# A change to a kernel

A Trainium2 kernel in raw Bass. Each change is traced through the code before it is run; then its result is given, and at the end why.

## The inputs

From the reference program:

~~~python
kernel_name = 'mk_cond_resid_d1_seqx_r4_d7d879'
_drawn_inputs = setup_inputs
def setup_inputs(seed: int=0):
    np.random.seed(seed)
    _w = jnp.asarray
    def _rec_inputs():
        import jax
        import jax.numpy as jnp
        _rk = jax.random.key(seed)
        x = -0.0005207 + 1.001 * jax.random.normal(jax.random.fold_in(_rk, 1), (16, 256, 256), jnp.float32)
        _lenS = 256 - jax.random.randint(jax.random.fold_in(_rk, 7), (16,), 0, max(1, 256 // 4) + 1, jnp.int32)
        _lenS2 = 256 - jax.random.randint(jax.random.fold_in(_rk, 8), (16,), 0, max(1, 256 // 4) + 1, jnp.int32)
        fside_Bx8_0 = jax.random.uniform(jax.random.fold_in(_rk, 11), (16, 8), jnp.float32, 0.0, 0.556406)
        condB_sharedgateprob = jax.random.uniform(jax.random.fold_in(_rk, 12), (16,), jnp.float32, 0.0, 0.794948)
        return (x, fside_Bx8_0, condB_sharedgateprob)
    x, fside_Bx8_0, condB_sharedgateprob = _rec_inputs()
    def _L0_cond_setup():
        import jax, jax.numpy as jnp
        import numpy as np
        E, B, S, D, F = (8, 2, 256, 256, 1024)
        key = jax.random.key(seed)
        ks = jax.random.split(key, 9)
        sc_d = 1.0 / np.sqrt(D)
        sc_f = 1.0 / np.sqrt(F)
        hidden_states = jax.random.normal(ks[0], (B, S, D), dtype=jnp.float32)
        gating_probs = jax.nn.softmax(jax.random.normal(ks[1], (B, E), dtype=jnp.float32), axis=-1)
        shared_gate_prob = jax.nn.sigmoid(jax.random.normal(ks[2], (B, 1), dtype=jnp.float32))
        Wg = jax.random.normal(ks[3], (E, D, F), dtype=jnp.float32) * sc_d
        Wu = jax.random.normal(ks[4], (E, D, F), dtype=jnp.float32) * sc_d
        Wd = jax.random.normal(ks[5], (E, F, D), dtype=jnp.float32) * sc_f
        Sg = jax.random.normal(ks[6], (D, F), dtype=jnp.float32) * sc_d
        Su = jax.random.normal(ks[7], (D, F), dtype=jnp.float32) * sc_d
        Sd = jax.random.normal(ks[8], (F, D), dtype=jnp.float32) * sc_f
        return {'hidden_states': hidden_states, 'gating_probs': gating_probs, 'shared_gate_prob': shared_gate_prob, 'Wg': Wg, 'Wu': Wu, 'Wd': Wd, 'Sg': Sg, 'Su': Su, 'Sd': Sd}
    _L0_cond_all = _L0_cond_setup()
    _L0_cond_in = {k: v for k, v in _L0_cond_all.items() if k in ('Wg', 'Wu', 'Wd', 'Sg', 'Su', 'Sd')}
    del _L0_cond_all
    return {'x': x, 'fside_Bx8_0': fside_Bx8_0, 'condB_sharedgateprob': condB_sharedgateprob, 'L0_cond_Wg': _L0_cond_in['Wg'], 'L0_cond_Wu': _L0_cond_in['Wu'], 'L0_cond_Wd': _L0_cond_in['Wd'], 'L0_cond_Sg': _L0_cond_in['Sg'], 'L0_cond_Su': _L0_cond_in['Su'], 'L0_cond_Sd': _L0_cond_in['Sd']}
def setup_inputs(seed=0):
    import zlib
    import numpy as np
    out = dict(_drawn_inputs(seed))
    spreads = {}
    factors = {}
    for name, (base, spread) in spreads.items():
        noise = np.random.default_rng([zlib.crc32(name.encode()), seed]).standard_normal(out[name].shape)
        drawn = base * np.exp(spread * noise) if base else spread * noise
        out[name] = jnp.asarray(drawn.astype(out[name].dtype))
    for name, factor in factors.items():
        out[name] = (out[name] * factor).astype(out[name].dtype)
    return out
~~~

## The kernel

This version passes the check below. Lines that stand in the diff are not repeated here, as marked.

~~~python
from contextlib import ExitStack
import concourse.bass as bass
from concourse import mybir
F32 = mybir.dt.float32
F32R = mybir.dt.float32r
ALU = mybir.AluOpType
# ... lines 7 to 324 stand in the diff
                nc.vector.tensor_copy(coef[:, ROUTED * BATCH :], shared_sb[:]).then_inc(coef_steps, 1)
                dve.wait_ge(coef_steps, 2)
# ... lines 327 to 373 stand in the diff
    from concourse.bass_utils import run_bass_kernel_spmd
    batch, seq, d = x.shape
    routed, _, f = L0_cond_Wg.shape
    tiles, dc, chunks = batch * seq // TOKENS, d // P, f // P
    xT = np.ascontiguousarray(np.asarray(x).reshape(tiles, TOKENS, dc, P).transpose(0, 3, 2, 1))
    def up(a):
        return a.reshape(-1, dc, P, chunks, P).transpose(0, 3, 2, 1, 4).reshape(-1, chunks, P, d)
    def down(a):
        return a.reshape(-1, chunks, P, d)
    w = np.concatenate(
        [
            np.concatenate([up(np.asarray(g)), up(np.asarray(u)), down(np.asarray(dn))], axis=3)
            for g, u, dn in ((L0_cond_Wg, L0_cond_Wu, L0_cond_Wd), (L0_cond_Sg, L0_cond_Su, L0_cond_Sd))
        ]
    )
    arrays = {
        "xT": xT,
        "w": np.ascontiguousarray(w),
        "probs": np.ascontiguousarray(fside_Bx8_0),
        "shared_gate": np.ascontiguousarray(condB_sharedgateprob),
    }
    nc = bacc.Bacc("TRN2", target_bir_lowering=False, num_devices=1)
    args = [nc.dram_tensor(n, a.shape, mybir.dt.from_np(a.dtype), kind="ExternalInput").ap() for n, a in arrays.items()]
    out = nc.dram_tensor("outT", xT.shape, F32, kind="ExternalOutput").ap()
    moe_kernel(nc, *args, out)
    r = run_bass_kernel_spmd(nc, [arrays], core_ids=[0])
    got = r.results[0]["outT"]
    return np.ascontiguousarray(got.transpose(0, 3, 2, 1)).reshape(batch, seq, d)
~~~

## The check

Each version is built for the chip and then run in the instruction-level simulator with its race detector on. The run must end, and the outputs must be finite and agree with the reference within bounds. A version can fail by a data race, a semaphore race, a deadlock, NaN or inf, wrong values, a read of memory that it has not written, or a refusal by the build. The simulator fills memory that was never written with NaN and refuses most reads of bytes that still belong to an earlier tile. The race detector takes semaphore waits and drains, with what follows from them, as order. Queue order serves between TensorE's matmuls and transposes, except in the row-tile case below; on another engine it does not order a compute instruction's write after an earlier compute instruction's read, whatever the distance. It also counts as data races, when nothing orders them, two engines on one PSUM bank and 32-partition quadrant, reads included; two matmuls from different row tiles of one tiling mode into one bank and quadrant; and two Pool instructions in which different Q7 cores both read or both write the same 16 partitions, the cores being counted from each operand's start partition. A wait on an engine's compute instruction covers its earlier compute instructions. Most reads of SBUF or PSUM bytes last written under another tensor's name are refused, padding included.

## Change 1, to the kernel above

~~~diff
--- before.py
+++ after.py
@@ -7,318 +7,402 @@
 ACT = mybir.ActivationFunctionType
 P = 128
 TOKENS = 512
-S_BUFS = 2
-H_BUFS = 4
+SLOTS = 4
+AHEAD = 2
+A11, A12, S3, A22, D0, D1, S1, S2, S4 = range(9)
+A21 = S3
+FORMS = 9
+RAW_FORMS = 6
+B11, T1, B21, T2, B22, T3, T4 = range(7)
+X_FORMS = 7
 def moe_kernel(nc, xT, w, probs, shared_gate, out):
     TILES, _, DC, _ = xT.shape
     EXPERTS, CHUNKS, _, W_COLS = w.shape
     BATCH, ROUTED = probs.shape
-    D = DC * P
     HALVES = BATCH // TILES
     SEQ = TOKENS // HALVES
-    assert EXPERTS == ROUTED + 1 and W_COLS == 3 * D and TILES % 2 == 0 and HALVES * TILES == BATCH
-    UNITS = TILES * CHUNKS
-    PAIRS = (TILES - 2) // 2
-    FREED = 2
-    LEAD = 3
-    GATE = slice(0, D)
-    REST = slice(D, 3 * D)
+    GROUPS = TILES // 2
+    PER = EXPERTS * CHUNKS
+    LAST = GROUPS * PER - 1
+    assert EXPERTS == ROUTED + 1 and W_COLS == RAW_FORMS * P and DC == 2 and TILES % 2 == 0
+    assert CHUNKS == 8 and HALVES * TILES == BATCH
     with ExitStack() as ctx:
         def sb(name, shape, dt=F32):
             return ctx.enter_context(nc.sbuf_tensor(name, shape, dt))
         def sem(name):
             return ctx.enter_context(nc.semaphore(name))
         acc = sb("acc", [P, TILES, DC, TOKENS])
-        x_hi = sb("x_hi", [P, TILES, DC, TOKENS], F32R)
-        x_lo = sb("x_lo", [P, TILES, DC, TOKENS], F32R)
-        w_raw = sb("w_raw", [P, CHUNKS, W_COLS])
-        w_hi = sb("w_hi", [P, CHUNKS, W_COLS], F32R)
-        w_lo = sb("w_lo", [P, CHUNKS, W_COLS], F32R)
-        silu = sb("silu", [P, S_BUFS, TOKENS])
-        h = sb("h", [P, S_BUFS, TOKENS])
-        h_hi = sb("h_hi", [P, H_BUFS, TOKENS], F32R)
-        h_lo = sb("h_lo", [P, H_BUFS, TOKENS], F32R)
+        x_sum = sb("x_sum", [P, 4, TOKENS])
+        x_hi = sb("x_hi", [P, 2, X_FORMS, TOKENS], F32R)
+        x_lo = sb("x_lo", [P, 2, X_FORMS, TOKENS], F32R)
+        w_raw = sb("w_raw", [P, SLOTS, FORMS * P])
+        w_hi = sb("w_hi", [P, SLOTS, FORMS * P], F32R)
+        w_lo = sb("w_lo", [P, SLOTS, FORMS * P], F32R)
+        tap_p1 = sb("tap_p1", [P, TOKENS])
+        tap_p5 = sb("tap_p5", [P, TOKENS])
+        tap_u2 = sb("tap_u2", [P, TOKENS])
+        gate = sb("gate", [P, 2, TOKENS])
+        up1 = sb("up1", [P, TOKENS])
+        silu = sb("silu", [P, 2, TOKENS])
+        h = sb("h", [P, 2, TOKENS])
+        h_hi = sb("h_hi", [P, 2, TOKENS], F32R)
+        h_lo = sb("h_lo", [P, 2, TOKENS], F32R)
         probs_sb = sb("probs_sb", [P, BATCH, ROUTED])
         shared_sb = sb("shared_sb", [P, BATCH])
         routed_part = sb("routed_part", [P, BATCH])
         coef = sb("coef", [P, EXPERTS * BATCH])
         warm = sb("warm", [P, 1])
-        gate_ps = ctx.enter_context(nc.psum_tensor("gate_ps", [P, 2, TOKENS], F32))
-        up_ps = ctx.enter_context(nc.psum_tensor("up_ps", [P, 2, TOKENS], F32))
+        chain_ps = ctx.enter_context(nc.psum_tensor("chain_ps", [P, 2, TOKENS], F32))
+        p2_ps = ctx.enter_context(nc.psum_tensor("p2_ps", [P, TOKENS], F32))
+        p53_ps = ctx.enter_context(nc.psum_tensor("p53_ps", [P, TOKENS], F32))
         down_ps = ctx.enter_context(nc.psum_tensor("down_ps", [P, 2, DC, TOKENS], F32))
-        w0_gate_loaded = sem("w0_gate_loaded")
-        x0_loaded = [sem(f"x0_loaded{c}") for c in range(DC)]
-        w_loaded = [sem(f"w_loaded{k}") for k in range(CHUNKS)]
-        x_loaded = [sem(f"x_loaded{t}") for t in range(1, TILES)]
+        x_loaded = [[sem(f"x_loaded{t}{c}") for c in range(DC)] for t in range(2)]
+        pair_loaded = [sem(f"pair{g}_loaded") for g in range(1, GROUPS)]
+        w_loaded = [sem(f"w_loaded{s}") for s in range(SLOTS)]
         gates_loaded = sem("gates_loaded")
         stored = sem("stored")
+        w_sums = sem("w_sums")
         w_hi_done = sem("w_hi_done")
-        w_split = sem("w_split")
-        w0_gate_hi_done = sem("w0_gate_hi_done")
-        w0_gate_split = sem("w0_gate_split")
-        x0_hi_done = [sem(f"x0_hi_done{c}") for c in range(DC)]
-        x0_split = sem("x0_split")
+        w_lo_done = sem("w_lo_done")
+        x_sums = sem("x_sums")
         x_hi_done = sem("x_hi_done")
-        x_split = sem("x_split")
-        gate_done = sem("gate_done")
-        up_done = sem("up_done")
-        down_done = sem("down_done")
-        silu_done = sem("silu_done")
-        prod_done = sem("prod_done")
-        h_hi_done = sem("h_hi_done")
-        h_split = sem("h_split")
-        tile_added = sem("tile_added")
-        last_sums = sem("last_sums")
-        last_added = sem("last_added")
+        x_lo_done = sem("x_lo_done")
+        p1_done = sem("p1_done")
+        p2_done = sem("p2_done")
+        p3_done = sem("p3_done")
+        p4_done = sem("p4_done")
+        p5_done = sem("p5_done")
+        p6_done = sem("p6_done")
+        p7_done = sem("p7_done")
+        down_done = [sem(f"down{t}_done") for t in range(2)]
+        p1_tapped = sem("p1_tapped")
+        p5_tapped = sem("p5_tapped")
+        u2_tapped = sem("u2_tapped")
+        silu_done = [sem(f"silu{t}_done") for t in range(2)]
+        h_hi_done = [sem(f"h{t}_hi_done") for t in range(2)]
+        gate0_done = sem("gate0_done")
+        gate1_done = sem("gate1_done")
+        up1_done = sem("up1_done")
+        h0_done = sem("h0_done")
+        h1_done = sem("h1_done")
+        h_lo_done = [sem(f"h{t}_lo_done") for t in range(2)]
+        added = [sem(f"added{t}") for t in range(2)]
         coef_steps = sem("coef_steps")
         warm_set = sem("warm_set")
         warmed = sem("warmed")
         block = ctx.enter_context(nc.Block())
+        def after(engine, signal, count):
+            if not isinstance(count, int) or count > 0:
+                engine.wait_ge(signal, count)
         @block.sync
         def _(sp):
             def load_weights(e, k):
-                sp.dma_start(w_raw[:, k, :], w[e, k]).then_inc(w_loaded[k], 16)
-            def load_tokens(t):
-                sp.dma_start(acc[:, t], xT[t]).then_inc(x_loaded[t - 1], 16)
-            sp.dma_start(acc[:, 0, 0, :], xT[0, :, 0, :]).then_inc(x0_loaded[0], 16)
-            sp.dma_start(w_raw[:, 0, GATE], w[0, 0, :, GATE]).then_inc(w0_gate_loaded, 16)
-            for c in range(1, DC):
-                sp.dma_start(acc[:, 0, c, :], xT[0, :, c, :]).then_inc(x0_loaded[c], 16)
-            sp.dma_start(w_raw[:, 0, REST], w[0, 0, :, REST]).then_inc(w_loaded[0], 16)
-            for k in range(1, CHUNKS):
+                sp.dma_start(w_raw[:, k % SLOTS, 0 : RAW_FORMS * P], w[e, k]).then_inc(w_loaded[k % SLOTS], 16)
+            def store(g):
+                for t in range(2):
+                    sp.wait_ge(added[t], g + 1)
+                    sp.dma_start(out[2 * g + t], acc[:, 2 * g + t]).then_inc(stored, 16)
+            def load_x(t, c):
+                sp.dma_start(acc[:, t, c, :], xT[t, :, c, :]).then_inc(x_loaded[t][c], 16)
+            load_x(0, 0)
+            load_weights(0, 0)
+            load_x(1, 0)
+            load_x(0, 1)
+            load_x(1, 1)
+            for k in range(1, SLOTS):
                 load_weights(0, k)
-            for t in range(1, TILES):
-                load_tokens(t)
-            with sp.Fori(1, EXPERTS) as e:
-                for k in range(CHUNKS):
-                    sp.wait_ge(w_split, (e - 1) * CHUNKS + k + 1)
-                    sp.dma_start(
-                        w_raw[:, k, :], w[bass.ds(e, 1), k, :, :].rearrange("a p c -> (a p) c")
-                    ).then_inc(w_loaded[k], 16)
-            with sp.Fori(0, TILES - 1) as t:
-                sp.wait_ge(tile_added, (EXPERTS - 1) * TILES + 1 + t)
-                sp.dma_start(
-                    out[bass.ds(t, 1)].rearrange("a p c n -> (a p) c n"),
-                    acc[:, bass.ds(t, 1)].rearrange("p a c n -> p (a c) n"),
-                ).then_inc(stored, 16)
-            for c in range(DC):
-                sp.wait_ge(last_added, c + 1)
-                sp.dma_start(out[TILES - 1, :, c, :], acc[:, TILES - 1, c, :]).then_inc(stored, 16)
-            sp.wait_ge(stored, 16 * (TILES - 1 + DC))
+            for t in range(2, TILES):
+                sp.dma_start(acc[:, t], xT[t]).then_inc(pair_loaded[t // 2 - 1], 16)
+            for g in range(GROUPS):
+                for k in range(SLOTS if g == 0 else 0, CHUNKS):
+                    sp.wait_ge(w_lo_done, g * PER + k - SLOTS + 1)
+                    load_weights(0, k)
+                if g > 0:
+                    store(g - 1)
+                with sp.Fori(1, EXPERTS) as e:
+                    for k in range(CHUNKS):
+                        sp.wait_ge(w_lo_done, g * PER + e * CHUNKS + k - SLOTS + 1)
+                        sp.dma_start(
+                            w_raw[:, k % SLOTS, 0 : RAW_FORMS * P],
+                            w[bass.ds(e, 1), k, :, :].rearrange("a p c -> (a p) c"),
+                        ).then_inc(w_loaded[k % SLOTS], 16)
+            store(GROUPS - 1)
+            sp.wait_ge(stored, 16 * TILES)
         @block.gpsimd
         def _(pool):
+            def cols(first, last):
+                return slice(first * P, (last + 1) * P)
+            def weight_sums(n, s):
+                raw = w_raw[:, s]
+                def step(dst, a, b, op):
+                    nc.gpsimd.tensor_tensor(raw[:, cols(dst, dst)], raw[:, cols(a, a)], raw[:, cols(b, b)], op).then_inc(
+                        w_sums, 1
+                    )
+                step(S1, A21, A22, ALU.add)
+                step(S3, A11, A21, ALU.subtract)
+                pool.wait_ge(w_sums, 4 * n + 1)
+                step(S2, S1, A11, ALU.subtract)
+                pool.wait_ge(w_sums, 4 * n + 3)
+                step(S4, A12, S2, ALU.subtract)
+            def weight_lo(n, s):
+                pool.wait_ge(w_hi_done, n + 1)
+                for part in range(3):
+                    c = cols(3 * part, 3 * part + 2)
+                    ins = nc.gpsimd.tensor_tensor(
+                        w_lo[:, s, c], w_raw[:, s, c], w_hi[:, s, c].bitcast(F32), ALU.subtract
+                    )
+                ins.then_inc(w_lo_done, 1)
+            def x_source(g, form):
+                t, c = {B11: (0, 0), B21: (0, 1), B22: (1, 1)}[form]
+                return acc[:, 2 * g + t, c, :]
+            def x_form(g, form):
+                x = [[acc[:, 2 * g + t, c, :] for t in range(2)] for c in range(DC)]
+                if form == T1:
+                    nc.gpsimd.tensor_tensor(x_sum[:, 0], x[0][1], x[0][0], ALU.subtract).then_inc(x_sums, 1)
+                elif form == T2:
+                    pool.wait_ge(x_sums, 4 * g + 1)
+                    nc.gpsimd.tensor_tensor(x_sum[:, 1], x[1][1], x_sum[:, 0], ALU.subtract).then_inc(x_sums, 1)
+                elif form == T3:
+                    nc.gpsimd.tensor_tensor(x_sum[:, 2], x[1][1], x[0][1], ALU.subtract).then_inc(x_sums, 1)
+                elif form == T4:
+                    pool.wait_ge(x_sums, 4 * g + 2)
+                    nc.gpsimd.tensor_tensor(x_sum[:, 3], x[1][0], x_sum[:, 1], ALU.subtract).then_inc(x_sums, 1)
+            def x_form_lo(g, form):
+                src = {T1: 0, T2: 1, T3: 2, T4: 3}.get(form)
+                full = x_source(g, form) if src is None else x_sum[:, src]
+                pool.wait_ge(x_hi_done, X_FORMS * g + form + 1)
+                nc.gpsimd.tensor_tensor(
+                    x_lo[:, g % 2, form], full, x_hi[:, g % 2, form].bitcast(F32), ALU.subtract
+                ).then_inc(x_lo_done, 1)
+            def w_arrived(n, s, uses):
+                pool.wait_ge(w_loaded[s], 16 * uses)
             pool.dma_start(probs_sb[:], probs.partition_broadcast(P)).then_inc(gates_loaded, 16)
             pool.dma_start(shared_sb[:], shared_gate.partition_broadcast(P)).then_inc(gates_loaded, 16)
-            for t in range(1, TILES):
-                pool.wait_ge(x_loaded[t - 1], 16)
-                nc.gpsimd.tensor_copy(x_hi[:, t], acc[:, t]).then_inc(x_hi_done, 1)
-                pool.wait_ge(x_hi_done, t)
-                nc.gpsimd.tensor_tensor(
-                    x_lo[:, t], acc[:, t], x_hi[:, t].bitcast(F32), ALU.subtract
-                ).then_inc(x_split, 1)
+            w_arrived(0, 0, 1)
+            weight_sums(0, 0)
+            for g in range(GROUPS):
+                def steady(e, k, form=None):
+                    n = g * PER + e * CHUNKS + k
+                    s = (k + 1) % SLOTS
+                    if not isinstance(n, int) or n < LAST:
+                        w_arrived(n + 1, s, g * PER // SLOTS + e * (CHUNKS // SLOTS) + (k + 1) // SLOTS + 1)
+                        weight_sums(n + 1, s)
+                    if form is not None:
+                        x_form(g + 1, form)
+                    weight_lo(n, k % SLOTS)
+                    if form is not None:
+                        x_form_lo(g + 1, form)
+                if g + 1 < GROUPS:
+                    pool.wait_ge(pair_loaded[g], 32)
+                for k in range(CHUNKS):
+                    steady(0, k, form=k if k < X_FORMS and g + 1 < GROUPS else None)
+                last_group = g == GROUPS - 1
+                with pool.Fori(1, EXPERTS - 1 if last_group else EXPERTS) as e:
+                    for k in range(CHUNKS):
+                        steady(e, k)
+                if last_group:
+                    for k in range(CHUNKS):
+                        steady(EXPERTS - 1, k)
         @block.tensor
         def _(pe):
-            def product(out_ps, k, cols, moving_hi, moving_lo, start, stop):
-                nc.tensor.matmul(out_ps, w_hi[:, k, cols], moving_hi, start=start, stop=False)
-                nc.tensor.matmul(out_ps, w_hi[:, k, cols], moving_lo, start=False, stop=False)
-                return nc.tensor.matmul(out_ps, w_lo[:, k, cols], moving_hi, start=False, stop=stop)
-            def tile_x(t):
-                if isinstance(t, int):
-                    return [(x_hi[:, t, c, :], x_lo[:, t, c, :]) for c in range(DC)]
-                return [
-                    tuple(x[:, bass.ds(t, 1), c, :].rearrange("p a n -> p (a n)") for x in (x_hi, x_lo))
-                    for c in range(DC)
-                ]
-            def first_gate():
-                g = gate_ps[:, 0, :]
+            def product(bank, s, form, hi, lo, start, stop, goes_on=False):
+                c = slice(form * P, (form + 1) * P)
+                on = dict(skip_group_check=goes_on)
+                nc.tensor.matmul(bank, w_hi[:, s, c], hi, start=start, stop=False, **on)
+                nc.tensor.matmul(bank, w_hi[:, s, c], lo, start=False, stop=False, **on)
+                return nc.tensor.matmul(bank, w_lo[:, s, c], hi, start=False, stop=stop, **on)
+            def down(g, k, t, start, stop):
                 for c in range(DC):
-                    cols = slice(c * P, (c + 1) * P)
-                    if c == 0:
-                        pe.wait_ge(w0_gate_hi_done, 1)
-                    pe.wait_ge(x0_hi_done[c], 1)
-                    nc.tensor.matmul(g, w_hi[:, 0, cols], x_hi[:, 0, c, :], start=(c == 0), stop=False)
-                    pe.wait_ge(x0_split, c + 1)
-                    nc.tensor.matmul(g, w_hi[:, 0, cols], x_lo[:, 0, c, :], start=False, stop=False)
-                pe.wait_ge(w0_gate_split, 1)
-                for c in range(DC):
-                    cols = slice(c * P, (c + 1) * P)
-                    last = nc.tensor.matmul(g, w_lo[:, 0, cols], x_hi[:, 0, c, :], start=False, stop=(c == DC - 1))
-                last.then_inc(gate_done, 1)
-            def gate_up(e, T, k, x, wait_banks=True, only_up=False):
-                pe.wait_ge(w_split, e * CHUNKS + k + 1)
-                sides = ((gate_ps, 0, gate_done, silu_done), (up_ps, D, up_done, prod_done))
-                for ps, column0, done, used in sides[1:] if only_up else sides:
-                    if wait_banks:
-                        pe.wait_ge(used, T * CHUNKS + k - 1)
-                    for c in range(DC):
-                        cols = slice(column0 + c * P, column0 + (c + 1) * P)
-                        last = product(ps[:, k % 2, :], k, cols, *x[c], start=(c == 0), stop=(c == DC - 1))
-                    last.then_inc(done, 1)
-            def down(T, k, parity, very_last=False):
-                pe.wait_ge(h_split, T * CHUNKS + k + 1)
-                for c in range(DC):
-                    cols = slice(2 * D + c * P, 2 * D + (c + 1) * P)
                     last = product(
-                        down_ps[:, parity, c, :], k, cols, h_hi[:, k % H_BUFS, :], h_lo[:, k % H_BUFS, :],
-                        start=(k == 0), stop=(k == CHUNKS - 1),
+                        down_ps[:, t, c, :], k % SLOTS, D0 + c, h_hi[:, t, :], h_lo[:, t, :], start, stop
                     )
-                    if very_last and c < DC - 1:
-                        last.then_inc(last_sums, 1)
-                last.then_inc(down_done, 1)
-            def tile(e, T, parity, x, following, wait_x=None, wait_added=True, next_expert=None):
+                last.then_inc(down_done[t], 1)
+            def unit(g, e, k, first=False):
+                n = g * PER + e * CHUNKS + k
+                s = k % SLOTS
+                chain = chain_ps[:, k % 2, :]
+                def x(form):
+                    if first:
+                        pe.wait_ge(x_lo_done, X_FORMS * g + form + 1)
+                    return x_hi[:, g % 2, form, :], x_lo[:, g % 2, form, :]
+                before = (g, k - 1) if k > 0 or not first else (g - 1, CHUNKS - 1)
+                opens = e == 0 and k == 1 if isinstance(e, int) else False
+                closes = first
+                pe.wait_ge(w_lo_done, n + 1)
+                after(pe, h0_done, n - 1)
+                product(chain, s, A11, *x(B11), start=True, stop=True).then_inc(p1_done, 1)
+                after(pe, gate1_done, n)
+                product(p53_ps[:], s, S1, *x(T1), start=True, stop=True).then_inc(p5_done, 1)
+                after(pe, gate0_done, n)
+                product(p2_ps[:], s, A12, *x(B21), start=True, stop=True).then_inc(p2_done, 1)
+                pe.wait_ge(p1_tapped, n + 1)
+                product(chain, s, S2, *x(T2), start=False, stop=True, goes_on=True).then_inc(p6_done, 1)
+                if not isinstance(n, int) or n > 0:
+                    pe.wait_ge(h_lo_done[1], n)
+                    if opens and g > 0:
+                        pe.wait_ge(added[1], g)
+                    down(before[0], (k - 1) % CHUNKS, 1, start=opens, stop=closes)
+                pe.wait_ge(p5_tapped, n + 1)
+                product(p53_ps[:], s, S4, *x(B22), start=False, stop=True, goes_on=True).then_inc(p3_done, 1)
+                pe.wait_ge(u2_tapped, n + 1)
+                product(chain, s, S3, *x(T3), start=False, stop=True, goes_on=True).then_inc(p7_done, 1)
+                if not isinstance(n, int) or n > 0:
+                    pe.wait_ge(h_lo_done[0], n)
+                    if opens and g > 0:
+                        pe.wait_ge(added[0], g)
+                    down(before[0], (k - 1) % CHUNKS, 0, start=opens, stop=closes)
+                pe.wait_ge(up1_done, n + 1)
+                product(chain, s, A22, *x(T4), start=False, stop=True, goes_on=True).then_inc(p4_done, 1)
+            for g in range(GROUPS):
                 for k in range(CHUNKS):
-                    down(T, k, parity)
-                    if k < CHUNKS - 2:
-                        gate_up(e, T, k + 2, x)
-                        continue
-                    if k == CHUNKS - 2 and wait_x is not None:
-                        pe.wait_ge(x_split, wait_x)
-                    if k == CHUNKS - 2 and wait_added:
-                        pe.wait_ge(tile_added, T)
-                    gate_up(e if next_expert is None else next_expert, T + 1, k + 2 - CHUNKS, following)
-            def last_tile(e, T, parity, x):
-                for k in range(CHUNKS):
-                    if k == CHUNKS - 3:
-                        gate_up(e, T, CHUNKS - 1, x)
-                    down(T, k, parity, very_last=(k == CHUNKS - 1))
-                    if k < CHUNKS - 3:
-                        gate_up(e, T, k + 2, x)
-            def pairs_of(e):
-                with pe.Fori(0, PAIRS) as q:
-                    t = 2 * q + 1
-                    T = e * TILES + t
-                    xs = [tile_x(t), tile_x(t + 1), tile_x(t + 2)]
-                    tile(e, T, 1, xs[0], xs[1], wait_x=t + 1)
-                    tile(e, T + 1, 0, xs[1], xs[2], wait_x=t + 2)
-            last_t = TILES - 1
-            first_gate()
-            gate_up(0, 0, 0, tile_x(0), wait_banks=False, only_up=True)
-            gate_up(0, 0, 1, tile_x(0), wait_banks=False)
-            tile(0, 0, 0, tile_x(0), tile_x(1), wait_x=1, wait_added=False)
-            with pe.Fori(0, EXPERTS - 1) as e:
-                pairs_of(e)
-                tile(e, e * TILES + last_t, 1, tile_x(last_t), tile_x(0), next_expert=e + 1)
-                tile(e + 1, (e + 1) * TILES, 0, tile_x(0), tile_x(1))
-            pairs_of(EXPERTS - 1)
-            last_tile(EXPERTS - 1, (EXPERTS - 1) * TILES + last_t, 1, tile_x(last_t))
+                    unit(g, 0, k, first=(k == 0))
+                with pe.Fori(1, EXPERTS) as e:
+                    for k in range(CHUNKS):
+                        unit(g, e, k)
+            for t in (1, 0):
+                pe.wait_ge(h_lo_done[t], LAST + 1)
+                down(GROUPS - 1, CHUNKS - 1, t, start=False, stop=True)
         @block.scalar
         def _(act):
-            def split_weights(e, k, down_unit=None):
-                act.wait_ge(w_loaded[k], (e + 1) * 16)
-                if down_unit is not None:
-                    act.wait_ge(down_done, down_unit + 1)
-                nc.scalar.copy(w_hi[:, k, :], w_raw[:, k, :]).then_inc(w_hi_done, 1)
-            def unit(T, k, first=False):
-                n = T * CHUNKS + k
-                act.wait_ge(gate_done, n + 1)
-                if not (first and k < S_BUFS):
-                    act.wait_ge(prod_done, n + 1 - S_BUFS)
-                nc.scalar.activation(silu[:, k % S_BUFS, :], gate_ps[:, k % 2, :], ACT.Silu).then_inc(silu_done, 1)
-                act.wait_ge(prod_done, n + 1)
-                if not (first and k < H_BUFS):
-                    act.wait_ge(down_done, n + 1 - H_BUFS)
-                nc.scalar.copy(h_hi[:, k % H_BUFS, :], h[:, k % S_BUFS, :]).then_inc(h_hi_done, 1)
-            def tile(T, first=False, splits=None):
-                for k in range(CHUNKS):
-                    unit(T, k, first)
-                    if splits is not None:
-                        splits(k)
-            def first_splits(k):
-                if k + LEAD < CHUNKS:
-                    split_weights(0, k + LEAD)
-            def late_splits(e, T_last):
-                def at(k):
-                    c = k + CHUNKS - FREED
-                    if c < CHUNKS:
-                        split_weights(e, c, T_last * CHUNKS + c)
-                return at
-            def early_splits(e, T_last):
-                def at(k):
-                    c = k - FREED
-                    if c >= 0:
-                        split_weights(e, c, T_last * CHUNKS + c)
-                return at
-            def pairs_of(e):
-                with act.Fori(0, PAIRS) as q:
-                    T = e * TILES + 2 * q + 1
-                    tile(T)
-                    tile(T + 1)
-            last_t = TILES - 1
+            def weight_hi(n, s):
+                act.wait_ge(w_sums, 4 * (n + 1))
+                after(act, down_done[0], n - SLOTS + 1)
+                nc.scalar.copy(w_hi[:, s, :], w_raw[:, s, :]).then_inc(w_hi_done, 1)
+            def x_form_hi(g, form):
+                src = {T1: 0, T2: 1, T3: 2, T4: 3}.get(form)
+                if src is None:
+                    t, c = {B11: (0, 0), B21: (0, 1), B22: (1, 1)}[form]
+                    full = acc[:, 2 * g + t, c, :]
+                    if g == 0:
+                        act.wait_ge(x_loaded[t][c], 16)
+                    else:
+                        act.wait_ge(pair_loaded[g - 1], 32)
+                else:
+                    full = x_sum[:, src]
+                    act.wait_ge(x_sums, 4 * g + src + 1)
+                after(act, p4_done, (g - 1) * PER)
+                nc.scalar.copy(x_hi[:, g % 2, form], full).then_inc(x_hi_done, 1)
+            def h_hi_of(t, n, done):
+                act.wait_ge(done, n + 1)
+                after(act, down_done[t], n)
+                nc.scalar.copy(h_hi[:, t], h[:, t]).then_inc(h_hi_done[t], 1)
+            def unit(g, e, k, form=None):
+                n = g * PER + e * CHUNKS + k
+                first = isinstance(n, int) and n == 0
+                act.wait_ge(p1_done, n + 1)
+                after(act, gate0_done, n)
+                nc.scalar.copy(tap_p1[:], chain_ps[:, k % 2, :]).then_inc(p1_tapped, 1)
+                act.wait_ge(p5_done, n + 1)
+                after(act, up1_done, n)
+                nc.scalar.copy(tap_p5[:], p53_ps[:]).then_inc(p5_tapped, 1)
+                if not first:
+                    h_hi_of(0, n - 1, h0_done)
+                act.wait_ge(p6_done, n + 1)
+                after(act, gate1_done, n)
+                nc.scalar.copy(tap_u2[:], chain_ps[:, k % 2, :]).then_inc(u2_tapped, 1)
+                act.wait_ge(gate0_done, n + 1)
+                after(act, h0_done, n)
+                nc.scalar.activation(silu[:, 0], gate[:, 0], ACT.Silu).then_inc(silu_done[0], 1)
+                if not isinstance(n, int) or n + AHEAD <= LAST:
+                    weight_hi(n + AHEAD, (k + AHEAD) % SLOTS)
+                if form is not None:
+                    x_form_hi(g + 1, form)
+                act.wait_ge(gate1_done, n + 1)
+                after(act, h1_done, n)
+                nc.scalar.activation(silu[:, 1], gate[:, 1], ACT.Silu).then_inc(silu_done[1], 1)
+                h_hi_of(1, n, h1_done)
             act.wait_ge(warm_set, 1)
             nc.scalar.activation(warm[:], warm[:], ACT.Silu).then_inc(warmed, 1)
-            act.wait_ge(w0_gate_loaded, 16)
-            nc.scalar.copy(w_hi[:, 0, GATE], w_raw[:, 0, GATE]).then_inc(w0_gate_hi_done, 1)
-            for c in range(1, DC):
-                act.wait_ge(x0_loaded[c], 16)
-                nc.scalar.copy(x_hi[:, 0, c, :], acc[:, 0, c, :]).then_inc(x0_hi_done[c], 1)
-            act.wait_ge(w_loaded[0], 16)
-            nc.scalar.copy(w_hi[:, 0, REST], w_raw[:, 0, REST]).then_inc(w_hi_done, 1)
-            for k in range(1, LEAD):
-                split_weights(0, k)
-            tile(0, first=True, splits=first_splits)
-            with act.Fori(0, EXPERTS - 1) as e:
-                pairs_of(e)
-                T_last = e * TILES + last_t
-                tile(T_last, splits=early_splits(e + 1, T_last))
-                tile(T_last + 1, splits=late_splits(e + 1, T_last))
-            pairs_of(EXPERTS - 1)
-            tile((EXPERTS - 1) * TILES + last_t)
+            x_form_hi(0, B11)
+            weight_hi(0, 0)
+            for form in range(1, X_FORMS):
+                x_form_hi(0, form)
+            weight_hi(1, 1)
+            for g in range(GROUPS):
+                for k in range(CHUNKS):
+                    unit(g, 0, k, form=k if k < X_FORMS and g + 1 < GROUPS else None)
+                last_group = g == GROUPS - 1
+                with act.Fori(1, EXPERTS - 1 if last_group else EXPERTS) as e:
+                    for k in range(CHUNKS):
+                        unit(g, e, k)
+                if last_group:
+                    for k in range(CHUNKS):
+                        unit(g, EXPERTS - 1, k)
+            h_hi_of(0, LAST, h0_done)
         @block.vector
         def _(dve):
-            def split_weights(e, k):
-                dve.wait_ge(w_hi_done, e * CHUNKS + k + 1)
-                nc.vector.tensor_tensor(
-                    w_lo[:, k, :], w_raw[:, k, :], w_hi[:, k, :].bitcast(F32), ALU.subtract
-                ).then_inc(w_split, 1)
-            def add_tile(T, t, parity, half):
-                if half == 0:
-                    dve.wait_ge(down_done, (T + 1) * CHUNKS)
-                s = slice(half * SEQ, (half + 1) * SEQ)
-                if isinstance(t, int):
-                    a = acc[:, t, :, s]
+            def coef_of(g, e, t, half):
+                c = e * BATCH + (2 * g + t) * HALVES + half
+                return coef[:, c : c + 1] if isinstance(c, int) else coef[:, bass.ds(c, 1)]
+            def half_of(half):
+                return slice(half * SEQ, (half + 1) * SEQ)
+            def h0(g, e, k, n):
+                dve.wait_ge(p4_done, n + 1)
+                dve.wait_ge(silu_done[0], n + 1)
+                after(dve, h_hi_done[0], n)
+                after(dve, h_lo_done[0], n)
+                for half in range(HALVES):
+                    s = half_of(half)
+                    ins = nc.vector.scalar_tensor_tensor(
+                        h[:, 0, s], silu[:, 0, s], coef_of(g, e, 0, half), chain_ps[:, k % 2, s], ALU.mult, ALU.mult
+                    )
+                ins.then_inc(h0_done, 1)
+            def h1(g, e, n):
+                dve.wait_ge(silu_done[1], n + 1)
+                dve.wait_ge(up1_done, n + 1)
+                after(dve, h_lo_done[1], n)
+                for half in range(HALVES):
+                    s = half_of(half)
+                    ins = nc.vector.scalar_tensor_tensor(
+                        h[:, 1, s], silu[:, 1, s], coef_of(g, e, 1, half), up1[:, s], ALU.mult, ALU.mult
+                    )
+                ins.then_inc(h1_done, 1)
+            def h_lo_of(t, n):
+                dve.wait_ge(h_hi_done[t], n + 1)
+                after(dve, down_done[t], n)
+                nc.vector.tensor_tensor(h_lo[:, t], h[:, t], h_hi[:, t].bitcast(F32), ALU.subtract).then_inc(
+                    h_lo_done[t], 1
+                )
+            def gate0(n):
+                dve.wait_ge(p2_done, n + 1)
+                dve.wait_ge(p1_tapped, n + 1)
+                after(dve, silu_done[0], n)
+                nc.vector.tensor_tensor(gate[:, 0], tap_p1[:], p2_ps[:], ALU.add).then_inc(gate0_done, 1)
+            def gate1(n):
+                dve.wait_ge(p3_done, n + 1)
+                dve.wait_ge(u2_tapped, n + 1)
+                after(dve, silu_done[1], n)
+                nc.vector.tensor_tensor(gate[:, 1], tap_u2[:], p53_ps[:], ALU.add).then_inc(gate1_done, 1)
+            def up_of_1(n, k):
+                dve.wait_ge(p7_done, n + 1)
+                dve.wait_ge(p5_tapped, n + 1)
+                after(dve, h1_done, n)
+                nc.vector.tensor_tensor(up1[:], tap_p5[:], chain_ps[:, k % 2, :], ALU.add).then_inc(up1_done, 1)
+            def add(g, t, n):
+                dve.wait_ge(down_done[t], n + 1)
+                a = acc[:, 2 * g + t]
+                nc.vector.tensor_tensor(a, down_ps[:, t], a, ALU.add).then_inc(added[t], 1)
+            def unit(g, e, k):
+                n = g * PER + e * CHUNKS + k
+                if isinstance(e, int) and e == 0 and k == 0:
+                    before = (g - 1, EXPERTS - 1, CHUNKS - 1)
+                elif k == 0:
+                    before = (g, e - 1, CHUNKS - 1)
                 else:
-                    a = acc[:, bass.ds(t, 1), :, s].rearrange("p a c n -> p (a c) n")
-                c = T * HALVES + half
-                c = coef[:, c : c + 1] if isinstance(c, int) else coef[:, bass.ds(c, 1)]
-                ins = nc.vector.scalar_tensor_tensor(a, down_ps[:, parity, :, s], c, a, ALU.mult, ALU.add)
-                if half == HALVES - 1:
-                    ins.then_inc(tile_added, 1)
-            def unit(T, k, first=False, between=None):
-                n = T * CHUNKS + k
-                dve.wait_ge(up_done, n + 1)
-                dve.wait_ge(silu_done, n + 1)
-                if not (first and k < S_BUFS):
-                    dve.wait_ge(h_split, n + 1 - S_BUFS)
-                nc.vector.tensor_tensor(
-                    h[:, k % S_BUFS, :], silu[:, k % S_BUFS, :], up_ps[:, k % 2, :], ALU.mult
-                ).then_inc(prod_done, 1)
-                if between is not None:
-                    between()
-                dve.wait_ge(h_hi_done, n + 1)
-                nc.vector.tensor_tensor(
-                    h_lo[:, k % H_BUFS, :], h[:, k % S_BUFS, :], h_hi[:, k % H_BUFS, :].bitcast(F32), ALU.subtract
-                ).then_inc(h_split, 1)
-            def tile(T, parity, previous=None, first=False, splits=None):
-                for k in range(CHUNKS):
-                    between = None
-                    if previous is not None and 1 <= k <= HALVES:
-                        def between(half=k - 1):
-                            add_tile(T - 1, previous, 1 - parity, half)
-                    unit(T, k, first, between)
-                    if splits is not None:
-                        splits(k)
-            def first_splits(k):
-                if k + LEAD < CHUNKS:
-                    split_weights(0, k + LEAD)
-            def late_splits(e):
-                return lambda k: split_weights(e, k + CHUNKS - FREED) if k < FREED else None
-            def early_splits(e):
-                return lambda k: split_weights(e, k - FREED) if k >= FREED else None
-            def pairs_of(e):
-                with dve.Fori(0, PAIRS) as q:
-                    T = e * TILES + 2 * q + 1
-                    tile(T, 1, previous=2 * q)
-                    tile(T + 1, 0, previous=2 * q + 1)
+                    before = (g, e, k - 1)
+                closes = before[0] != g
+                if before[0] >= 0:
+                    h0(*before, n - 1)
+                    h_lo_of(1, n - 1)
+                gate0(n)
+                if before[0] >= 0:
+                    h_lo_of(0, n - 1)
+                gate1(n)
+                up_of_1(n, k)
+                h1(g, e, n)
+                if closes and before[0] >= 0:
+                    for t in (1, 0):
+                        add(before[0], t, n - 1)
             def coefficients():
                 dve.wait_ge(gates_loaded, 32)
                 nc.vector.tensor_scalar(routed_part[:], shared_sb[:], -1.0, 1.0, ALU.mult, ALU.add).then_inc(coef_steps, 1)
@@ -327,47 +411,44 @@
                 for e in range(ROUTED):
                     nc.vector.tensor_tensor(coef[:, e * BATCH : (e + 1) * BATCH], probs_sb[:, :, e], routed_part[:], ALU.mult).then_inc(coef_steps, 1)
                 dve.wait_ge(coef_steps, 2 + ROUTED)
-            last_t = TILES - 1
+            def first_x():
+                x = [[acc[:, t, c, :] for t in range(2)] for c in range(DC)]
+                def lo(form, full):
+                    dve.wait_ge(x_hi_done, form + 1)
+                    nc.vector.tensor_tensor(
+                        x_lo[:, 0, form], full, x_hi[:, 0, form].bitcast(F32), ALU.subtract
+                    ).then_inc(x_lo_done, 1)
+                dve.wait_ge(x_loaded[0][0], 16)
+                dve.wait_ge(x_loaded[1][0], 16)
+                nc.vector.tensor_tensor(x_sum[:, 0], x[0][1], x[0][0], ALU.subtract).then_inc(x_sums, 1)
+                lo(B11, x[0][0])
+                dve.wait_ge(x_loaded[0][1], 16)
+                dve.wait_ge(x_loaded[1][1], 16)
+                dve.wait_ge(x_sums, 1)
+                nc.vector.tensor_tensor(x_sum[:, 1], x[1][1], x_sum[:, 0], ALU.subtract).then_inc(x_sums, 1)
+                lo(T1, x_sum[:, 0])
+                nc.vector.tensor_tensor(x_sum[:, 2], x[1][1], x[0][1], ALU.subtract).then_inc(x_sums, 1)
+                lo(B21, x[1][0])
+                dve.wait_ge(x_sums, 2)
+                nc.vector.tensor_tensor(x_sum[:, 3], x[1][0], x_sum[:, 1], ALU.subtract).then_inc(x_sums, 1)
+                lo(T2, x_sum[:, 1])
+                lo(B22, x[1][1])
+                lo(T3, x_sum[:, 2])
+                lo(T4, x_sum[:, 3])
             nc.vector.memset(warm[:], 0.0).then_inc(warm_set, 1)
-            dve.wait_ge(x0_loaded[0], 16)
-            nc.vector.tensor_copy(x_hi[:, 0, 0, :], acc[:, 0, 0, :]).then_inc(x0_hi_done[0], 1)
-            for c in range(DC):
-                dve.wait_ge(x0_hi_done[c], 1)
-                nc.vector.tensor_tensor(
-                    x_lo[:, 0, c, :], acc[:, 0, c, :], x_hi[:, 0, c, :].bitcast(F32), ALU.subtract
-                ).then_inc(x0_split, 1)
-            dve.wait_ge(w0_gate_hi_done, 1)
-            nc.vector.tensor_tensor(
-                w_lo[:, 0, GATE], w_raw[:, 0, GATE], w_hi[:, 0, GATE].bitcast(F32), ALU.subtract
-            ).then_inc(w0_gate_split, 1)
-            dve.wait_ge(w_hi_done, 1)
-            nc.vector.tensor_tensor(
-                w_lo[:, 0, REST], w_raw[:, 0, REST], w_hi[:, 0, REST].bitcast(F32), ALU.subtract
-            ).then_inc(w_split, 1)
-            for k in range(1, LEAD):
-                split_weights(0, k)
-            tile(0, 0, first=True, splits=first_splits)
+            first_x()
             coefficients()
-            with dve.Fori(0, EXPERTS - 1) as e:
-                pairs_of(e)
-                T_last = e * TILES + last_t
-                tile(T_last, 1, previous=last_t - 1, splits=early_splits(e + 1))
-                tile(T_last + 1, 0, previous=last_t, splits=late_splits(e + 1))
-            pairs_of(EXPERTS - 1)
-            T_last = (EXPERTS - 1) * TILES + last_t
-            tile(T_last, 1, previous=last_t - 1)
-            for c in range(DC):
-                if c < DC - 1:
-                    dve.wait_ge(last_sums, c + 1)
-                else:
-                    dve.wait_ge(down_done, (T_last + 1) * CHUNKS)
-                for half in range(HALVES):
-                    s = slice(half * SEQ, (half + 1) * SEQ)
-                    a, at = acc[:, last_t, c, s], T_last * HALVES + half
-                    ins = nc.vector.scalar_tensor_tensor(
-                        a, down_ps[:, 1, c, s], coef[:, at : at + 1], a, ALU.mult, ALU.add
-                    )
-                ins.then_inc(last_added, 1)
+            for g in range(GROUPS):
+                for k in range(CHUNKS):
+                    unit(g, 0, k)
+                with dve.Fori(1, EXPERTS) as e:
+                    for k in range(CHUNKS):
+                        unit(g, e, k)
+            h0(GROUPS - 1, EXPERTS - 1, CHUNKS - 1, LAST)
+            h_lo_of(1, LAST)
+            h_lo_of(0, LAST)
+            for t in (1, 0):
+                add(GROUPS - 1, t, LAST)
 def kernel(x, fside_Bx8_0, condB_sharedgateprob, L0_cond_Wg, L0_cond_Wu, L0_cond_Wd, L0_cond_Sg, L0_cond_Su, L0_cond_Sd):
     import numpy as np
     import concourse.bacc as bacc
~~~

### Trace

1. The diff, hunk by hunk.
 - Constants: `SLOTS = 4`, `AHEAD = 2`, nine weight forms with `A21 = S3`, seven x forms.
 - Buffers: `acc` kept; `x_sum`, `x_hi`/`x_lo` of two groups, four-slot `w_raw`/`w_hi`/`w_lo`, taps, `gate`, `up1`, two-deep `h`; PSUM `chain_ps`, `p2_ps`, `p53_ps`, `down_ps`.
 - Semaphores: a new set, with `w_sums`, `w_hi_done`, `w_lo_done`, `x_sums`, `x_hi_done`, `x_lo_done` central.
 - sync: loads into slot `k % SLOTS`, stores per group.
 - gpsimd: sums of weights and x, all low parts after the first group.
 - tensor: seven products per unit, four of them continued in a tapped bank.
 - scalar: high parts, taps, Silu. vector: `h`, gates, `up1`, the low parts of the first x, the group add.

2. Shapes. 16*256/512 gives TILES = 8, GROUPS = 4, HALVES = 2, CHUNKS = 8, EXPERTS = 9, PER = 72, LAST = 287. SBUF per partition: acc 32768, x_sum 8192, x_hi and x_lo 57344, three weight buffers 55296, taps 6144, gate 4096, up1 2048, silu 4096, h 4096, h_hi and h_lo 8192, small ones about 1.2 KB. The total is near 183500 bytes, and the Trainium skill's SBUF page gives about 208 KiB usable. PSUM: 2 + 1 + 1 + 4 = 8 banks, exactly the eight there are.

3. Algebra. S1 = A21 + A22, S2 = S1 - A11, S3 = A11 - A21, S4 = A12 - S2; T1 = B12 - B11, T2 = B22 - T1, T3 = B22 - B12, T4 = B21 - T2. The chain P1 + P6 + P7 + A22*T4 gives the up half of tile 0, because T4 carries the flipped sign. P1 + P2 is gate 0; (P1 + P6) + (P5 + P3) is gate 1; (P1 + P6 + P7) + P5 is up 1. All four blocks are right. Folding `coef` into `h` before `down` lets one bank sum all experts.

4. PSUM continuation. P1 has `start=True`; P6, P7 and P4 have `start=False` in the same bank. By the Trainium skill's PSUM page a matmul without first_mm adds where the bit is set, and a ScalarE read leaves the bits alone. Each continuation waits for its reader: `p1_tapped`, `u2_tapped`, `up1_done`; for p53, `p5_tapped`. P5 of unit n waits `gate1_done` n, P2 waits `gate0_done` n, and P1 waits `h0_done` n-1, which is unit n-2, the last user of that chain bank. These close.

5. Slot reuse. `weight_hi(n+2)` waits `down_done[0]` >= n-1, so unit n-2, the previous user of slot (n+2)%4, has finished its t=0 down, and its t=1 down was issued earlier on the same PE. The load into a slot waits `w_lo_done` of its previous unit, and that low part itself waited for `w_hi_done`. Both close.

6. Pool sums, first trip, n = 0, s = 0. `w_arrived(0, 0, 1)` waits w_loaded[0] >= 16. Then `step(S1, A21, A22, ALU.add)` reads columns 256:384 (A21 is form 2) and 384:512 and writes form 6. Directly after it, `step(S3, A11, A21, ALU.subtract)` writes form 2, because `A21 = S3` makes them the same columns. Is the write of form 2 ordered after the S1 step's read of it? The first wait, `pool.wait_ge(w_sums, 4 * n + 1)`, stands after the S3 step. Between the two steps only Pool queue order exists, and the check does not take that as ordering a write after an earlier read on an engine other than TensorE. No other engine supplies a chain from the S1 step to the S3 step: they are adjacent. The pair is an unordered read and write of w_raw[:, 0, 256:384]. It is met on every schedule, at the first weight unit.

7. Would the values suffer on the chip? The Trainium skill's GPSIMD page has each core serve its own 16 partitions in both instructions, so an S1 read of S3's new value is unlikely. That changes nothing for the detector, whose rule goes by ordering.

8. The later sums. S2 waits w_sums >= 1 for S1. S4 waits w_sums >= 3, the third increment being S2's. The reads are ordered. The in-place operand of S3 is inside one instruction, element for element.

9. Pool against ACT while the next group's x is formed. Trip g = 0, e = 0, k = 0, form = 0 (B11). Before it, w_sums = 4. Pool's `steady(0, 0, form=0)` runs `weight_sums(1, 1)`, so w_sums = 8; then `weight_lo(0, 0)`; then `x_form_lo(1, B11)`, which waits `x_hi_done` >= 7*1 + 0 + 1 = 8. The ACT prologue issues `x_form_hi(0, ...)` seven times, giving 7. The eighth is `x_form_hi(g + 1, form)` in ACT `unit(0, 0, 0)`.

10. In that unit ACT first runs `weight_hi(n + AHEAD, ...)` = `weight_hi(2, 2)`, which waits `w_sums` >= 4*3 = 12. Values 9 to 12 come from `weight_sums(2, 2)`, called in Pool's `steady(0, 1)`, behind the blocked `x_form_lo(1, B11)`. Can anything else raise w_sums? Only `step` increments it. ACT waits for 12 with 8 present, and Pool waits for 8 with 7 present. This is a cycle, certain on every schedule. The prologue's `weight_hi(1, 1)` needs only w_sums 8, which Pool reaches, so the stop comes in unit 0.

11. Shared counters. `x_lo_done` and `x_sums` are raised by vector in group 0 and by gpsimd later. Pool's first later increments sit behind x_hi_done >= 8, and ACT would reach that only after gate0_done >= 1, which follows all of `first_x`. The orders of increments 0..6 and T1..T4 agree with the waits. This closes.

12. The vector engine's own reuse. `h0` waits `h_lo_done[0]` n before rewriting `h[:, 0]`; `h1` waits `h_lo_done[1]` n; `gate0` waits `silu_done[0]`. `h_lo` is rewritten after `down_done[t]` n. `add` waits all 72 units' `down_done` before reading, and PE waits `added` before the opening matmul. These close.

13. Weighing. There are two certain faults. The deadlock of steps 9 and 10 lies in unit 0 after PE has run products, with ACT past its taps and the first Silu. The unordered pair of step 6 lies in the second Pool compute instruction, well before that point. If the detector reports at the access, the data race on w_raw form 2 comes first; a detector that reported only after a finished run would leave the hang as the result. The forecast is a data race, with the hang close behind.

Verdict before the run: it fails with a data race (chance of passing: 2 in 100).

### Result

The version deadlocked.

~~~text
DeadlockException: Deadlock detected!
simulate(): machine quiescent with 56 timeline(s) still parked — deadlock:
  core 0 I-1672: parked on SemWait { wait: SyncWait { sync_type: semaphore, id: 115, ant_name: Some("w_lo_done"), wait_mode: sem_ge_imm, wait_value: Some(2), wait_reg: None }, receive_overhead_ns: 29 }
  core 0 I-1693: parked on Device
~~~

## Trying a fix

Steps 9 and 10 found this cycle. It leaves `w_lo_done` at 1, while SP's k = 5 load and PE's unit 1 both need 2, the message's value. `x_form_hi` must precede `weight_hi(n + AHEAD, ...)`. Step 6's unordered pair also needs its wait before the S3 step.

~~~diff
--- before.py
+++ after.py
@@ -140,6 +140,6 @@
                     )
                 step(S1, A21, A22, ALU.add)
+                pool.wait_ge(w_sums, 4 * n + 1)
                 step(S3, A11, A21, ALU.subtract)
-                pool.wait_ge(w_sums, 4 * n + 1)
                 step(S2, S1, A11, ALU.subtract)
                 pool.wait_ge(w_sums, 4 * n + 3)
@@ -304,8 +304,8 @@
                 after(act, h0_done, n)
                 nc.scalar.activation(silu[:, 0], gate[:, 0], ACT.Silu).then_inc(silu_done[0], 1)
+                if form is not None:
+                    x_form_hi(g + 1, form)
                 if not isinstance(n, int) or n + AHEAD <= LAST:
                     weight_hi(n + AHEAD, (k + AHEAD) % SLOTS)
-                if form is not None:
-                    x_form_hi(g + 1, form)
                 act.wait_ge(gate1_done, n + 1)
                 after(act, h1_done, n)
~~~

ACT now raises `x_hi_done` to 8 before it waits for `w_sums` 12, so Pool can reach the sums of unit 2. The copy still follows `gate0_done`, which orders Pool's rewrite of `x_sum` after `first_x`. The moved wait counts only the S1 increment and orders the S3 write after that read; counts and space stay unchanged. The remaining risk is a later race or a value error that the early stop hid. Chance of passing: 86 in 100.

The patched version passed the check.

The run confirms that the new ACT order breaks the cycle and that no later fault follows in the check; the patched version was not run on a chip. The patch cures it, and `weight_hi` now queues behind the x copy. "must precede" is too strong: a later `x_form_lo` would also do.

## Why change 1 failed

Steps 9 and 10 decide it from the code: two in-order queues stop when each one's wait needs an increment queued behind the other's wait.

Before the change no such cycle could form. ACT's waits named no counter that Pool raised, and Pool made both `x_hi` and `x_lo` of tiles 1 onward itself, waiting only for `x_loaded` and its own `x_hi_done`.

A chip executing the same waits would hang too (not run).

The trace in hindsight. Steps 9 and 10 reached the cause with the right counts. Step 1 misassigns the low parts: gpsimd makes `w_lo` in the first group too, and vector makes `h_lo` in every group; the verdict did not rest on this. Step 13 ranked the race of step 6 first, and the run did not bear that out: it got past `step(S1, A21, A22, ALU.add)` and `step(S3, A11, A21, ALU.subtract)` and reported only the deadlock.

No printed line orders that pair in the failing version, so by the check's wording the objection stands. The detector did not refuse it in the failing run, which executed both steps; the patched version has the wait between the two steps. On the chip, step 7 holds: both operands start at partition 0, and the Trainium skill's GPSIMD page has each core take its own share of one instruction before the next.

Step 13 left open when the detector reports, while the cycle of step 10 followed from printed counts alone.

To carry over. When one engine prepares inputs for another with a lookahead and a second handshake is added between them, write both queues in order for the first unit in which both handshakes occur, and for each later stretch where their order differs, and compare each wait value with the increments already issued. A cycle closed by those counts stops the run unless a fault met earlier is reported first.
